# A change to a kernel

A Trainium2 kernel in Tile. Each change is traced through the code before it is run; then its result is given, and at the end why.

## The inputs

From the reference program:

~~~python
kernel_name = 'mk_conv_seq_d4_conv_nhwc64_59bde8'
~~~

The reference program's inputs, by name, type and shape:

~~~text
x: float32 [4, 64, 64, 64]
L0_conv_Wq: float32 [64, 64]
L0_conv_bq: float32 [64]
L0_conv_Wk: float32 [64, 64]
L0_conv_bk: float32 [64]
L0_conv_Wv: float32 [64, 64]
L0_conv_bv: float32 [64]
L0_conv_gamma: float32 [1]
L1_conv_w_theta: float32 [64, 8]
L1_conv_w_phi: float32 [64, 8]
L1_conv_w_g: float32 [64, 32]
L1_conv_w_o: float32 [32, 64]
L1_conv_b_o: float32 [64]
L1_conv_u_theta: float32 [8]
L1_conv_u_phi: float32 [8]
L1_conv_u_g: float32 [32]
L1_conv_u_o: float32 [64]
L1_conv_sigma: float32 []
L2_conv_gn_w: float32 [64]
L2_conv_gn_b: float32 [64]
L2_conv_Wq: float32 [64, 64]
L2_conv_bq: float32 [64]
L2_conv_Wk: float32 [64, 64]
L2_conv_bk: float32 [64]
L2_conv_Wv: float32 [64, 64]
L2_conv_bv: float32 [64]
L2_conv_Wp: float32 [64, 64]
L2_conv_bp: float32 [64]
L3_conv_gamma: float32 [64]
L3_conv_beta: float32 [64]
L3_conv_wq: float32 [64, 64]
L3_conv_bq: float32 [64]
L3_conv_wk: float32 [64, 64]
L3_conv_bk: float32 [64]
L3_conv_wv: float32 [64, 64]
L3_conv_bv: float32 [64]
L3_conv_wp: float32 [64, 64]
L3_conv_bp: float32 [64]
~~~

## The kernel

This version passes the check below. Parts that the changes do not touch are left out, as marked.

~~~python
from contextlib import ExitStack
import concourse.bass as bass
import concourse.tile as tile
from concourse import mybir
from concourse.bass import ds
from concourse.masks import make_identity
FP = mybir.dt.float32
I32 = mybir.dt.int32
AF = mybir.ActivationFunctionType
ALU = mybir.AluOpType
AX = mybir.AxisListType
PSUM = bass.MemoryType.PSUM
SUM_MIN, SUM_MAX = 1e-25, 1e30
def general_path(tc: tile.TileContext, a: dict, out: bass.AP):
    ctx = ExitStack()
    with ctx:
        nc = tc.nc
        x = a["x"]
        B, H, W, C = x.shape
        N = H * W
        P = 128
        NB = N // P
        CH = 1024
        NCH = N // CH
        const = ctx.enter_context(tc.tile_pool(name="const", bufs=1))
        small = ctx.enter_context(tc.tile_pool(name="small", bufs=4))
        xin_p = ctx.enter_context(tc.tile_pool(name="xin", bufs=2))
        xa_p = ctx.enter_context(tc.tile_pool(name="xa", bufs=2))
        qk_p = ctx.enter_context(tc.tile_pool(name="qk", bufs=1))
        v_p = ctx.enter_context(tc.tile_pool(name="v", bufs=2))
        p_p = ctx.enter_context(tc.tile_pool(name="p", bufs=9))
        pt_p = ctx.enter_context(tc.tile_pool(name="pt", bufs=3))
        o_p = ctx.enter_context(tc.tile_pool(name="o", bufs=2))
        ps_s = ctx.enter_context(tc.tile_pool(name="ps_s", bufs=2, space=PSUM))
        ps_t = ctx.enter_context(tc.tile_pool(name="ps_t", bufs=2, space=PSUM))
        ps_o = ctx.enter_context(tc.tile_pool(name="ps_o", bufs=2, space=PSUM))
        def s_tile():
            return ps_s.tile([P, CH], FP, tag="s", name="s")
        def t_tile():
            return ps_t.tile([P, 512], FP, tag="t", name="t")
        def o_tile():
            return ps_o.tile([P, 512], FP, tag="o", name="o")
        def load_x(b):
            t = xin_p.tile([P, NB, C], FP, tag="xin", name="xin")
            half = NB // 2
            src = x[b].rearrange("h w c -> (h w) c").rearrange("(t p) c -> p t c", p=P)
            nc.sync.dma_start(t[:, :half, :], src[:, :half, :])
            nc.sync.dma_start(t[:, half:, :], src[:, half:, :])
            return t
        xin = load_x(0)
        def ctile(shape, name):
            return const.tile(shape, FP, tag=name, name=name)
        def column(dst, src):
            nc.scalar.dma_start(dst, src.rearrange("(c o) -> c o", o=1))
        def rows(dst, src):
            nc.scalar.dma_start(dst, src.partition_broadcast(dst.shape[0]))
        ident = ctile([P, P], "ident")
        make_identity(nc, ident)
        ones = ctile([C, C], "ones")
        nc.gpsimd.memset(ones, 1.0)
        avg2 = ctile([C, C], "avg2")
        nc.gpsimd.memset(avg2, 1.0 / (2 * N))
        avg3 = ctile([C, 8, C // 8], "avg3")
        nc.gpsimd.memset(avg3, 1.0 / (C // 8 * N))
        for base, mult in ((0, 1), (C // 8 - 1, -1)):
            nc.gpsimd.affine_select(
                out=avg3, in_=avg3, compare_op=ALU.is_ge, fill=0.0, base=base,
                pattern=[[-mult * (C // 8), 8], [0, C // 8]], channel_multiplier=mult,
            )
        avg3 = avg3.rearrange("p g j -> p (g j)")
        def twice(name, src):
            t = ctile([C, 2, C], name)
            for i in range(2):
                nc.scalar.dma_start(t[:, i, :], src)
            return t.rearrange("p i f -> p (i f)")
        def column_twice(name, src):
            t = ctile([P, 1], name)
            for i in range(2):
                column(t[i * C : (i + 1) * C, :], src)
            return t
# ... lines 81 to 132 left out
            def col(name):
                return ctile([r, 1], f"{name}_{n}")
            def inverse_norm(dst, squares):
                nc.scalar.activation(dst, squares, AF.Sqrt)
                nc.vector.tensor_scalar(dst, dst, 1e-12, None, ALU.add)
                nc.vector.reciprocal(dst, dst)
# ... lines 139 to 162 left out
        wth1, wpg1 = ctile([C, 64], "wth1"), ctile([C, 96], "wpg1")
        nc.gpsimd.memset(wth1, 0.0)
        nc.gpsimd.memset(wpg1, 0.0)
        wo1 = ctile([D2 + 1, C], "wo1")
        nc.scalar.dma_start(wo1[D2 : D2 + 1, :], a["L1_conv_b_o"].rearrange("(o c) -> o c", o=1))
# ... lines 168 to 171 left out
        def scores(dst, q, blk, k, c, kk, step):
            for i in range(2):
                r = slice(i * step, i * step + kk)
                nc.tensor.matmul(
                    dst[:, ds(i * 512, 512)],
                    q[r, ds(blk * P, P)],
                    k[r, ds(c * CH + i * 512, 512)],
                    start=True, stop=True,
                )
        def project(dst, w, rhs, m, evacuate):
            for c in range(NCH):
                s = s_tile()
                for i in range(2):
                    nc.tensor.matmul(
                        s[:m, ds(i * 512, 512)], w, rhs[:, ds(c * CH + i * 512, 512)],
                        start=True, stop=True,
                    )
                evacuate(c, dst, s)
        def biased(bias):
            def evacuate(c, dst, s):
                if c % 2 == 0:
                    nc.vector.tensor_scalar(dst[:, ds(c * CH, CH)], s, bias, None, ALU.add)
                else:
                    nc.scalar.activation(dst[:, ds(c * CH, CH)], s, AF.Identity, bias=bias)
            return evacuate
        def values(v, w, bias, rhs):
            for g in range(NB // 8):
                t = t_tile().rearrange("p (i f) -> p i f", f=C)
                for i in range(8):
                    nc.tensor.matmul(t[:, i, :], rhs[:, ds((g * 8 + i) * P, P)], w, start=True, stop=True)
                nc.vector.tensor_tensor(
                    v[:, g * 8 : g * 8 + 8, 0:C], t, bias.unsqueeze(1).to_broadcast([P, 8, C]), ALU.add
                )
        def attention(q, k, v, kk, step, nch, d, group, finish):
            units = NB * nch
            st = {}
            nms, os, on = {}, {}, {}
            late = {}
            def stage_s(u):
                blk, c = divmod(u, nch)
                if c == 0:
                    nms[blk] = small.tile([P, nch], FP, tag=f"nm{nch}", name="nm")
                s = s_tile()
                scores(s, q, blk, k, c, kk, step)
                return s
            def stage_exp(u, s):
                blk, c = divmod(u, nch)
                nm = nms[blk]
                nc.vector.tensor_reduce(nm[:, c : c + 1], s, AX.X, ALU.max, negate=True)
                p = p_p.tile([P, CH], FP, tag="p", name="p")
                nc.scalar.activation(p, s, AF.Exp, bias=nm[:, c : c + 1])
                return p
            def stage_t(u, p):
                pt = pt_p.tile([P, 8, P], FP, tag="pt", name="pt")
                for h in range(2):
                    t = t_tile().rearrange("p (i f) -> p i f", f=P)
                    for i in range(4):
                        nc.tensor.transpose(t[:, i, :], p[:, ds((4 * h + i) * P, P)], ident)
                    if h == 0:
                        nc.vector.tensor_copy(pt[:, 0:4, :], t)
                    else:
                        nc.scalar.copy(pt[:, 4:8, :], t)
                return pt
            def stage_av(u, pt):
                blk, c = divmod(u, nch)
                if c == 0:
                    os[blk] = o_tile()
# ... lines 239 to 243 left out
                if c == nch - 1:
                    combine(blk, o)
                    g, i = divmod(blk, group)
                    if i == group - 1:
                        late.setdefault(u + 4, []).append(g)
            def combine(blk, o):
                nm = nms.pop(blk)
                del os[blk]
                g, i = divmod(blk, group)
                if i == 0:
                    on[g] = o_p.tile([P, group, d], FP, tag=f"on{d}", name="on")
                if nch == 1:
                    total = o[:, 0, :]
                else:
                    least = small.tile([P, 1], FP, tag="least", name="least")
                    nc.vector.tensor_reduce(least, nm, AX.X, ALU.min)
                    wgt = small.tile([P, nch], FP, tag="wgt", name="wgt")
                    nc.scalar.activation(wgt, nm, AF.Exp, bias=least, scale=-1.0)
                    ow = small.tile([P, nch, d], FP, tag="ow", name="ow")
                    nc.vector.tensor_tensor(
                        ow, o, wgt.unsqueeze(2).to_broadcast([P, nch, d]), ALU.mult
                    )
                    total = small.tile([P, d], FP, tag="total", name="total")
                    nc.vector.tensor_reduce(total, ow.rearrange("p c f -> p f c"), AX.X, ALU.add)
                rz = small.tile([P, 1], FP, tag="rz", name="rz")
                nc.vector.reciprocal(rz, total[:, d - 1 : d])
                nc.vector.tensor_scalar(on[g][:, i, :], total, rz, None, ALU.mult)
            for u in range(units + 6):
                if u < units:
                    s = stage_s(u)
                if 0 <= u - 1 < units:
                    st["pt", u - 1] = stage_t(u - 1, st.pop(("p", u - 1)))
                if u < units:
                    st["p", u] = stage_exp(u, s)
                if 0 <= u - 2 < units:
                    stage_av(u - 2, st.pop(("pt", u - 2)))
                for g in late.pop(u - 2, ()):
                    finish(g, on.pop(g))
            assert not late and not on
        def transposed(o, d, name):
            t = t_tile()
            for i in range(4):
                nc.tensor.transpose(t[:d, ds(i * P, P)], o[:, i, :], ident)
            oT = o_p.tile([d, 512], FP, tag=name, name=name)
            nc.scalar.copy(oT, t[:d, :])
            return oT
        def big(name):
            return qk_p.tile([P, N], FP, tag=name, name=name)
        def xa(name):
            return xa_p.tile([C, N], FP, tag="xa", name=name)
        def layer0(xin):
            xT = xa("x0")
            for g in range(NB // 4):
                t = t_tile()
                for i in range(4):
                    nc.tensor.transpose(t[:C, ds(i * P, P)], xin[:, g * 4 + i, :], ident)
                (nc.vector.tensor_copy if g % 2 else nc.scalar.copy)(xT[:, ds(g * 512, 512)], t[:C, :])
            q, k = big("q"), big("k")
            project(q, wq0, xT, P, biased(bq0))
            project(k, wk0, xT, P, biased(bk0))
            v = v_p.tile([P, NB, C + 1], FP, tag="v", name="v0")
            values(v, wv0, bv0, xT)
            acc = [o_tile(), o_tile(), t_tile(), t_tile()]
            LAG = 6
            ps, vs, nms, zs = {}, {}, {}, {}
            for u in range(NB * NCH + LAG):
                if u < NB * NCH:
                    i, c = divmod(u, NCH)
                    if c == 0:
                        nms[i] = small.tile([P, NCH], FP, tag="nm0", name="nm0")
                        zs[i] = small.tile([P, NCH], FP, tag="z0", name="z0")
# ... lines 315 to 318 left out
                    p = ps[u] = p_p.tile([P, CH], FP, tag="p", name="p")
                    nc.scalar.activation(p, s, AF.Exp, bias=nm[:, c : c + 1], accum_out=z[:, c : c + 1])
                    if c == NCH - 1:
                        least = small.tile([P, 1], FP, tag="least", name="least")
                        nc.vector.tensor_reduce(least, nm, AX.X, ALU.min)
                        wgt = small.tile([P, NCH], FP, tag="wgt", name="wgt")
                        nc.scalar.activation(wgt, nm, AF.Exp, bias=least, scale=-1.0)
                        nc.vector.tensor_tensor(z, z, wgt, ALU.mult)
                        rz = small.tile([P, 1], FP, tag="rz", name="rz")
                        nc.vector.tensor_reduce(rz, z, AX.X, ALU.add)
                        nc.vector.reciprocal(rz, rz)
                        nc.vector.tensor_scalar(wgt, wgt, rz, None, ALU.mult)
                        vs[i] = o_p.tile([P, NCH, C], FP, tag="vs", name="vs")
                        nc.gpsimd.tensor_tensor(
                            vs[i],
                            v[:, i, 0:C].unsqueeze(1).to_broadcast([P, NCH, C]),
                            wgt.unsqueeze(2).to_broadcast([P, NCH, C]),
                            ALU.mult,
                        )
                        del nms[i], zs[i]
                if u >= LAG:
                    i, c = divmod(u - LAG, NCH)
                    p = ps.pop(u - LAG)
                    for h in range(2):
                        nc.tensor.matmul(
                            acc[c][h * C : (h + 1) * C, :], vs[i][:, c, :], p[:, ds(h * 512, 512)],
                            start=(i == 0), stop=(i == NB - 1),
                        )
            x1 = xa("x1")
            for c in range(NCH):
                for h in range(2):
                    cols = ds(c * CH + h * 512, 512)
                    nc.vector.scalar_tensor_tensor(
                        x1[:, cols], acc[c][h * C : (h + 1) * C, :], gamma0, xT[:, cols], ALU.mult, ALU.add
                    )
            return x1
        def layer1(x1):
            q, k = big("q"), big("k")
            def plain(c, dst, s):
                (nc.vector.tensor_copy if c % 2 else nc.scalar.copy)(dst[:64, ds(c * CH, CH)], s[:64, :])
            def pooled(c, dst, s):
                nc.vector.tensor_reduce(
                    dst[:96, ds(c * (CH // 4), CH // 4)].rearrange("p (a b) -> p a b", b=W // 2),
                    s[:96, :].rearrange("p (a i b j) -> p a b i j", i=2, b=W // 2, j=2),
                    AX.XY, ALU.max,
                )
            project(q, wth1, x1, 64, plain)
            project(k, wpg1, x1, 96, pooled)
            M = N // 4
            g = v_p.tile([P, M // P, D2 + 1], FP, tag="g", name="g1")
            nc.gpsimd.memset(g[:, :, D2 : D2 + 1], 1.0)
            t = t_tile().rearrange("p (i f) -> p i f", f=D2)
            for i in range(M // P):
# ... lines 372 to 374 left out
            def finish(i, o):
                oT = transposed(o, D2 + 1, "oT1")
                cols = ds(i * 512, 512)
                t = t_tile()
                nc.tensor.matmul(t[:C, :], wo1, oT, start=True, stop=True)
                nc.vector.scalar_tensor_tensor(
                    x2[:, cols], t[:C, :], sigma1, x1[:, cols], ALU.mult, ALU.add
                )
            attention(q, k, g, D8, 32, 1, D2 + 1, 4, finish)
            return x2
        def inverse_deviation(dst, var, eps):
            nc.vector.tensor_scalar(dst, var, eps, None, ALU.add)
            nc.scalar.activation(dst, dst, AF.Sqrt)
            nc.vector.reciprocal(dst, dst)
        def layer2(x2):
            G = C // 2
            xc, sq = big("q"), big("k")
            grouped = lambda ap: ap.rearrange("p (g r) -> p g r", g=G)
            stat = small.tile([C, G], FP, tag="stat2", name="stat2")
            mean = small.tile([C, G], FP, tag="mean2", name="mean2")
# ... lines 395 to 398 left out
            nc.vector.tensor_tensor(
                grouped(xc[:C, :]), grouped(x2),
                mean.unsqueeze(2).to_broadcast([C, G, N // G]), ALU.subtract,
            )
            nc.scalar.activation(sq[:C, :], xc[:C, :], AF.Square)
            stat = small.tile([C, G], FP, tag="stat2", name="stat2")
# ... lines 405 to 407 left out
            rstd = small.tile([C, G], FP, tag="rstd2", name="rstd2")
            inverse_deviation(rstd, t[:C, :G], 1e-5)
            fac = small.tile([C, C], FP, tag="fac2", name="fac2")
            nc.vector.tensor_tensor(
                fac.rearrange("p (g j) -> p g j", j=2), gw2.rearrange("p (g j) -> p g j", j=2),
                rstd.unsqueeze(2).to_broadcast([C, G, 2]), ALU.mult,
            )
            xn = xa("xn2").rearrange("p (h c) -> p h c", c=H)
            xnc = xn.rearrange("p h c -> p c h")
            nc.vector.tensor_tensor(
                xnc, xc[:C, :].rearrange("p (c h) -> p c h", h=W),
                fac.unsqueeze(2).to_broadcast([C, H, W]), ALU.mult,
            )
            nc.vector.tensor_tensor(xn, xn, gb2.unsqueeze(1).to_broadcast([C, W, H]), ALU.add)
            q, k = big("q"), big("k")
            v = v_p.tile([P, NB, H + 1], FP, tag="v", name="v2")
            nc.gpsimd.memset(v[:, :, H : H + 1], 1.0)
            for g in range(W // 4):
                t = t_tile().rearrange("p (h i f) -> p h i f", h=4, i=2)
                for i in range(4):
                    for r in range(2):
                        nc.tensor.matmul(
                            t[r * C : (r + 1) * C, i, :, :].rearrange("p i f -> p (i f)"),
                            xn[:, 4 * g + i, :], wqk2, start=True, stop=True,
                        )
                for i, dst in enumerate((q, k)):
                    nc.vector.tensor_tensor(
                        dst[:, ds(g * 4 * C, 4 * C)].rearrange("p (h f) -> p h f", f=C), t[:, :, i, :],
                        bqk2[:, i, :].unsqueeze(1).to_broadcast([P, 4, C]), ALU.add,
                    )
            xe = xn.rearrange("p (t r) c -> p r t c", r=2)
            for g in range(NB // 8):
                t = t_tile()
                for r in range(2):
                    nc.tensor.matmul(
                        t[r * C : (r + 1) * C, :], wv2, xe[:, r, 8 * g : 8 * g + 8, :], start=True, stop=True
                    )
                nc.scalar.activation(
                    v[:, 8 * g : 8 * g + 8, 0:H], t.rearrange("p (t c) -> p t c", c=H), AF.Identity, bias=bv2
                )
            x3 = xa("x3")
            view = lambda ap: ap.rearrange("p (c t r) -> p r t c", c=H, r=2)
            x2v, x3v = view(x2), view(x3)
            def finish(g, o):
                for r in range(2):
                    t = t_tile()
                    rr = slice(r * C, (r + 1) * C)
                    nc.tensor.matmul(t[:C, :], wp2[rr, :], o[rr, :, 0:H], start=True, stop=True)
                    nc.vector.scalar_tensor_tensor(
                        x3v[:, r, 8 * g : 8 * g + 8, :], t[:C, :].rearrange("p (t c) -> p t c", c=H), bp2,
                        x2v[:, r, 8 * g : 8 * g + 8, :], ALU.add, ALU.add,
                    )
            attention(q, k, v, H, H, NCH, H + 1, 8, finish)
            return x3
        def layer3(x3, dst):
            h, sq = xa("h3"), big("k")
            stat = small.tile([C, 1], FP, tag="stat3", name="stat3")
            nc.vector.tensor_reduce(stat, x3, AX.X, ALU.add)
            t = t_tile()
            nc.tensor.matmul(t[:C, 0:1], avg3, stat, start=True, stop=True)
            mean = small.tile([C, 1], FP, tag="mean3", name="mean3")
            nc.vector.tensor_copy(mean, t[:C, 0:1])
            nc.vector.tensor_scalar(h, x3, mean, None, ALU.subtract)
            stat = small.tile([C, 1], FP, tag="stat3", name="stat3")
            nc.scalar.activation(sq[:C, :], h, AF.Square, accum_out=stat)
            t = t_tile()
            nc.tensor.matmul(t[:C, 0:1], avg3, stat, start=True, stop=True)
            fac = small.tile([C, 1], FP, tag="fac3", name="fac3")
            inverse_deviation(fac, t[:C, 0:1], 1e-3)
            nc.vector.tensor_tensor(fac, fac, g3, ALU.mult)
            nc.vector.tensor_scalar(h, h, fac, b3, ALU.mult, ALU.add)
            q, k = big("q"), big("k")
            project(q, wq3, h, P, biased(bq3))
            project(k, wk3, h, P, biased(bk3))
            v = v_p.tile([P, NB, C + 1], FP, tag="v", name="v3")
            nc.gpsimd.memset(v[:, :, C : C + 1], 1.0)
            values(v, wv3, bv3, h)
            def finish(g, o):
                oT = transposed(o, C + 1, "oT3")
                t = t_tile().rearrange("p (i f) -> p i f", f=C)
                for i in range(4):
                    nc.tensor.matmul(t[:, i, :], oT[:, ds(i * P, P)], wp3, start=True, stop=False)
                    nc.tensor.matmul(
                        t[:, i, :], h[:, ds((g * 4 + i) * P, P)], ident[:C, :C], start=False, stop=True
                    )
                y = o_p.tile([P, 4, C], FP, tag="y", name="y")
                nc.vector.tensor_copy(y, t[:, 0:4, :])
                nc.sync.dma_start(dst[:, g * 4 : g * 4 + 4, :], y)
            attention(q, k, v, C, C, NCH, C + 1, 4, finish)
        nc.vector.tensor_scalar(wq3, wq3, 0.125, None, ALU.mult)
        nc.vector.tensor_scalar(bq3, bq3, 0.125, None, ALU.mult)
        for b in range(B):
            here = xin
            if b + 1 < B:
                xin = load_x(b + 1)
            dst = out[b].rearrange("h w c -> (h w) c").rearrange("(t p) c -> p t c", p=P)
            layer3(layer2(layer1(layer0(here))), dst)
def fast_path(tc: tile.TileContext, a: dict, out: bass.AP, bad):
    nc = tc.nc
    x = a["x"]
    B, H, W, C = x.shape
    N = H * W
    P = 128
    W2 = W // 2
    S = N // 2
    NC = S // 512
    NB = N // P
    D8, D2 = C // 8, C // 2
    ctx = ExitStack()
    pool = lambda name, bufs, **kw: ctx.enter_context(tc.tile_pool(name=name, bufs=bufs, **kw))
    const, small = pool("const", 1), pool("small", 4)
    xin_p, xa_p, qk_p, v_p = pool("xin", 2), pool("xa", 3), pool("qk", 1), pool("v", 2)
    p_p, z_p, o_p = pool("p", 10), pool("z", 2), pool("o", 2)
    ps_s, ps_a = pool("ps_s", 2, space=PSUM), pool("ps_a", 4, space=PSUM)
    def s_tile():
        return ps_s.tile([P, 1024], FP, tag="s", name="s")
    def a_tile(name):
        return ps_a.tile([P, 512], FP, tag="a", name=name)
    def tokens(ap):
        return ap.rearrange("(k r) (i w) c -> r w k i c", r=4, i=2)
    def load_x(b):
        t = xin_p.tile([P, NB // 2, 2, C], FP, tag="xin", name="xin")
        src = tokens(x[b])
        for r in range(4):
            for i in range(2):
                nc.sync.dma_start(t[r * W2 : (r + 1) * W2, :, i, :], src[r, :, :, i, :])
        return t
    def ctile(shape, name):
        return const.tile(shape, FP, tag=name, name=name)
    load = nc.scalar.dma_start
    def column(name, src, reps=2):
        t = ctile([P, 1], name)
        n = P // reps
        for i in range(reps):
            load(t[i * n : (i + 1) * n, :], src.rearrange("(c o) -> c o", o=1))
        return t
    def rows(dst, src):
        load(dst, src.partition_broadcast(dst.shape[0]))
    def diagonal(name, src):
        t = ctile([P, P], name)
        nc.gpsimd.memset(t, 0.0)
        for i in range(2):
            load(t[i * C : (i + 1) * C, i * C : (i + 1) * C], src)
        return t
    def fourfold(name, src):
        t = ctile([P, P], name)
        for i in range(2):
            for j in range(2):
                load(t[i * C : (i + 1) * C, j * C : (j + 1) * C], src)
        return t
    xin = load_x(0)
    ident = ctile([P, P], "ident")
    make_identity(nc, ident)
    ones = ctile([P, P], "ones")
    nc.gpsimd.memset(ones, 1.0)
    ok = ctile([P, 512], "ok")
    nc.gpsimd.memset(ok, 1.0)
    wq0, wk0, wv0 = fourfold("wq0", a["L0_conv_Wq"]), diagonal("wk0", a["L0_conv_Wk"]), diagonal("wv0", a["L0_conv_Wv"])
    bq0, bk0 = column("bq0", a["L0_conv_bq"]), column("bk0", a["L0_conv_bk"])
    bv0 = ctile([P, C], "bv0")
    rows(bv0, a["L0_conv_bv"])
    gamma0 = ctile([P, 1], "gamma0")
    rows(gamma0, a["L0_conv_gamma"])
    avg2 = ctile([P, P], "avg2")
    nc.gpsimd.memset(avg2, 1.0 / (2 * N))
    avg16 = ctile([P, 16, D8], "avg16")
    nc.gpsimd.memset(avg16, 1.0 / (D8 * N))
    for base, mult in ((0, 1), (D8 - 1, -1)):
        nc.gpsimd.affine_select(
            out=avg16, in_=avg16, compare_op=ALU.is_ge, fill=0.0, base=base,
            pattern=[[-mult * D8, 16], [0, D8]], channel_multiplier=mult,
        )
    avg3 = ctile([P, 2, 8, D8], "avg3")
    for i in range(2):
        nc.gpsimd.tensor_tensor(avg3[:, i, :, :], avg16[:, 0:8, :], avg16[:, 8:16, :], ALU.add)
    avg3 = avg3.rearrange("p i g j -> p (i g j)")
    sigma1 = ctile([P, 1], "sigma1")
    rows(sigma1, a["L1_conv_sigma"])
    bo1 = column("bo1", a["L1_conv_b_o"])
    nc.vector.tensor_tensor(bo1, bo1, sigma1, ALU.mult)
    gw2, gb2 = ctile([P, C], "gw2"), ctile([P, C], "gb2")
    rows(gw2, a["L2_conv_gn_w"])
    rows(gb2, a["L2_conv_gn_b"])
    bq2, bk2 = ctile([P, C], "bq2"), ctile([P, C], "bk2")
    rows(bq2, a["L2_conv_bq"])
    rows(bk2, a["L2_conv_bk"])
    nc.vector.tensor_scalar(bq2, bq2, 0.125, None, ALU.mult)
    bv2, bp2 = column("bv2", a["L2_conv_bv"]), column("bp2", a["L2_conv_bp"])
    wq3, wk3, wv3 = diagonal("wq3", a["L3_conv_wq"]), fourfold("wk3", a["L3_conv_wk"]), diagonal("wv3", a["L3_conv_wv"])
    wp3 = diagonal("wp3", a["L3_conv_wp"])
    bq3, bk3, bp3 = column("bq3", a["L3_conv_bq"]), column("bk3", a["L3_conv_bk"]), column("bp3", a["L3_conv_bp"])
    bv3 = ctile([P, C], "bv3")
    rows(bv3, a["L3_conv_bv"])
    g3, b3 = column("g3", a["L3_conv_gamma"]), column("b3", a["L3_conv_beta"])
    nc.vector.tensor_scalar(wq3, wq3, 0.125, None, ALU.mult)
    nc.vector.tensor_scalar(bq3, bq3, 0.125, None, ALU.mult)
    wl2 = ctile([C, 4, 2, C], "wl2")
    for i, n in enumerate(("Wq", "Wk", "Wv", "Wp")):
        for j in range(2):
            load(wl2[:, i, j, :], a["L2_conv_" + n])
    wt = a_tile("wt").rearrange("p (i f) -> p i f", f=C)
    for i in range(4):
        nc.tensor.transpose(wt[:, i, :], wl2[:, i, :, :].rearrange("p j f -> p (j f)"), ident[:C, :C])
    w2 = ctile([P, 4, C], "w2")
    nc.vector.tensor_copy(w2, wt[:, 0:4, :])
    nc.vector.tensor_scalar(w2[:, 0, :], w2[:, 0, :], 0.125, None, ALU.mult)
    wqk2 = w2[:, 0:2, :].rearrange("p i f -> p (i f)")
    wv2, wp2 = w2[:, 2, :], w2[:, 3, :]
    def spectral(n, dsts, factor=None):
# ... lines 617 to 622 left out
        def col(name):
            return ctile([P, 1], f"{name}_{n}")
        def inverse_norm(dst, squares):
            nc.scalar.activation(dst, squares, AF.Sqrt)
            nc.vector.tensor_scalar(dst, dst, 1e-12, None, ALU.add)
            nc.vector.reciprocal(dst, dst)
# ... lines 629 to 649 left out
        if factor is not None:
            nc.vector.tensor_tensor(rs, rs, factor, ALU.mult)
        for dst, part, cols in dsts:
            nc.vector.tensor_scalar(dst, w[part, cols], rs[part, :], None, ALU.mult)
    wth1, wpg1 = ctile([P, P], "wth1"), ctile([P, P], "wpg1")
    wo1 = [ctile([P, P], f"wo1_{e}") for e in range(2)]
    for t in (wth1, wpg1, *wo1):
        nc.gpsimd.memset(t, 0.0)
    every = slice(0, P)
    half = lambda i: slice(i * C, (i + 1) * C)
    quarter = lambda q: slice(q * 32, q * 32 + 32)
    spectral("theta", [(wth1[half(q % 2), q * 32 : q * 32 + D8], half(q % 2), slice(0, D8)) for q in range(4)])
    spectral("phi", [(wpg1[:, q * 32 : q * 32 + D8], every, slice(0, D8)) for q in range(4)])
    spectral("g", [(wpg1[:, q * 32 + D8 : q * 32 + 2 * D8], every, slice(q * D8, q * D8 + D8)) for q in range(4)])
    spectral(
        "o",
        [(wo1[q // 2][quarter(q), half(q % 2)], quarter(q), slice(0, C)) for q in range(4)],
        factor=sigma1,
    )
    def evacuate(i, dst, src, bias=None):
        if i % 2:
            if bias is None:
                nc.vector.tensor_copy(dst, src)
            else:
                nc.vector.tensor_scalar(dst, src, bias, None, ALU.add)
        elif bias is None:
            nc.scalar.copy(dst, src)
        else:
            nc.scalar.activation(dst, src, AF.Identity, bias=bias)
    def chunk(c):
        return ds(c * 512, 512)
    def project_stacked(dst, w, rhs, bias, odd):
        for j in range(NC // 2):
            s = s_tile()
            for i in range(2):
                nc.tensor.matmul(s[:, chunk(i)], w, rhs[:, chunk(2 * j + i)], start=True, stop=True)
            evacuate(j + odd, dst[:, ds(j * 1024, 1024)], s, bias)
    def project_twice(dst, w, rhs, bias, odd):
        for c in range(NC):
            s = s_tile()
            for i in range(2):
                nc.tensor.matmul(s[:, chunk(i)], w[half(i), :], rhs[half(i), chunk(c)], start=True, stop=True)
            evacuate(c + odd, dst[:, :, chunk(c)], s.rearrange("p (i f) -> p i f", i=2), bias)
    def values(v, w, rhs, bias):
        for g in range(2):
            s = s_tile()
            for k in range(8):
                nc.tensor.matmul(s[:, ds(k * P, P)], rhs[:, ds((g * 8 + k) * P, P)], w, start=True, stop=True)
            nc.vector.tensor_tensor(
                v[:, g * 16 : g * 16 + 16, :], s.rearrange("p (k f) -> p k f", f=C),
                bias.unsqueeze(1).to_broadcast([P, 16, C]), ALU.add,
            )
    def in_range(r, width):
        o, t = ok[:, 0:width], o_p.tile([P, 512], FP, tag="holds", name="holds")[:, 0:width]
        for bound, holds in ((1.0 / SUM_MAX, ALU.is_ge), (1.0 / SUM_MIN, ALU.is_le)):
            nc.gpsimd.tensor_scalar(t, r, bound, None, holds)
            nc.gpsimd.tensor_tensor(o, o, t, ALU.mult)
    def xa(name):
        return xa_p.tile([P, S], FP, tag="xa", name=name)
    def twofold(name):
        return qk_p.tile([P, 2, S], FP, tag=name, name=name)
    def pipeline(n, lag, first, then, hooks):
        for u in range(0, n + lag, 2):
            for i in (u, u + 1):
                if i < n:
                    first(i)
            for i in (u - lag, u - lag + 1):
                if 0 <= i < n:
                    then(i)
                    for f in hooks.pop(i, ()):
                        f()
        for u in sorted(hooks):
            for f in hooks[u]:
                f()
    def layer0(xin):
        xT = xa("x0")
        for g in range(NC):
            t = a_tile("t")
            for i in range(4):
                nc.tensor.transpose(t[:, ds(i * P, P)], xin[:, g * 4 + i, :, :].rearrange("p i c -> p (i c)"), ident)
            evacuate(g, xT[:, chunk(g)], t)
        q, k = twofold("q"), qk_p.tile([P, S], FP, tag="ks", name="k")
        project_twice(q, wq0, xT, bq0, 0)
        project_stacked(k, wk0, xT, bk0, 0)
        v = v_p.tile([P, NB, C], FP, tag="v", name="v")
        values(v, wv0, xT, bv0)
        acc = [a_tile("acc") for _ in range(NC)]
        rz = z_p.tile([P, NB], FP, tag="rz", name="rz")
        ps, vs, zs = {}, {}, {}
        def first(u):
            m, c = divmod(u, NC)
            if c == 0:
                zs[m] = small.tile([P, NC], FP, tag="z0", name="z0")
            s = s_tile()
            for i in range(2):
                nc.tensor.matmul(
                    s[:, chunk(i)], q[half(i), m % 2, ds(m // 2 * P, P)], k[half(i), chunk(c)],
                    start=True, stop=True,
                )
            p = ps[u] = p_p.tile([P, 1024], FP, tag="p", name="p")
            nc.scalar.activation(p, s, AF.Exp, accum_out=zs[m][:, c : c + 1])
            if c == NC - 1:
                z = small.tile([P, 1], FP, tag="zsum", name="zsum")
                nc.vector.tensor_reduce(z, zs.pop(m), AX.X, ALU.add)
                nc.vector.reciprocal(rz[:, m : m + 1], z)
                vs[m] = o_p.tile([P, C], FP, tag="vs", name="vs")
                nc.vector.tensor_scalar(vs[m], v[:, m, :], rz[:, m : m + 1], None, ALU.mult)
        def then(u):
            m, c = divmod(u, NC)
            p = ps.pop(u)
            for i in range(2):
                nc.tensor.matmul(
                    acc[c][half(i), :], vs[m], p[:, chunk(i)], start=(m == 0), stop=(m == NB - 1)
                )
        pipeline(NB * NC, 6, first, then, {})
        in_range(rz, NB)
        x1 = xa("x1")
        for c in range(NC):
            nc.vector.scalar_tensor_tensor(x1[:, chunk(c)], acc[c], gamma0, xT[:, chunk(c)], ALU.mult, ALU.add)
        return x1
    def layer1(x1):
        th = qk_p.tile([P, S], FP, tag="ks", name="th")
        project_stacked(th, wth1, x1, None, 0)
        M = N // 4
        pg = qk_p.tile([P, M], FP, tag="pg", name="pg")
        for c in range(NC):
            s = s_tile()
            for i in range(2):
                nc.tensor.matmul(s[:, chunk(i)], wpg1[half(i), :], x1[half(i), chunk(c)], start=True, stop=True)
            nc.vector.tensor_reduce(
                pg[:, ds(c * 256, 256)].rearrange("p (a b) -> p a b", b=16),
                s.rearrange("p (a i b j) -> p a b i j", i=2, b=16, j=2), AX.XY, ALU.max,
            )
        g = v_p.tile([P, M // P, 4, D8], FP, tag="g", name="g")
        s = s_tile()
        for k in range(M // P):
            nc.tensor.transpose(s[:, ds(k * P, P)], pg[:, ds(k * P, P)], ident)
        nc.vector.tensor_copy(g, s.rearrange("p (k q f) -> p k q f", q=4, f=32)[:, :, :, D8 : 2 * D8])
        x2 = xa("x2")
        NK = M // P
        ps, accs, zaccs = {}, {}, {}
        def first(u):
            j, k = divmod(u // 2, NK)
            e = u % 2
            s = s_tile()
            for i in range(2):
                r = slice((2 * e + i) * 32, (2 * e + i) * 32 + D8)
                nc.tensor.matmul(s[:, chunk(i)], pg[r, ds(k * P, P)], th[r, chunk(2 * j + e)], start=True, stop=True)
            p = ps[u] = p_p.tile([P, 1024], FP, tag="p", name="p")
            nc.scalar.activation(p, s, AF.Exp)
            if k == 0:
                if e == 0:
                    zaccs[j] = z_p.tile([P, 2, 1024], FP, tag="zacc", name="zacc")
                nc.vector.tensor_copy(zaccs[j][:, e, :], p)
            else:
                nc.vector.tensor_tensor(zaccs[j][:, e, :], zaccs[j][:, e, :], p, ALU.add)
        def then(u):
            j, k = divmod(u // 2, NK)
            e = u % 2
            if k == 0 and e == 0:
                accs[j] = a_tile("acc")
            p = ps.pop(u)
            for i in range(2):
                nc.tensor.matmul(
                    accs[j][quarter(2 * e + i), :], g[:, k, :, :].rearrange("p q f -> p (q f)"), p[:, chunk(i)],
                    start=(k == 0), stop=(k == NK - 1),
                )
        def finish(j):
            z = a_tile("zt")
            for q in range(4):
                nc.tensor.matmul(
                    z[quarter(q), :], ones[:, 0:32], zaccs[j][:, q // 2, chunk(q % 2)], start=True, stop=True
                )
            r = o_p.tile([P, 512], FP, tag="r", name="r")
            nc.vector.reciprocal(r, z)
            in_range(r, 512)
            o = o_p.tile([P, 512], FP, tag="o", name="o")
            nc.vector.tensor_tensor(o, accs.pop(j), r, ALU.mult)
            for e in range(2):
                t = a_tile("t")
                nc.tensor.matmul(t, wo1[e], o, start=True, stop=True)
                c = chunk(2 * j + e)
                nc.vector.scalar_tensor_tensor(x2[:, c], t, bo1, x1[:, c], ALU.add, ALU.add)
        pipeline(4 * NK, 2, first, then, {2 * NK - 1 + 4: [lambda: finish(0)], 4 * NK: [lambda: finish(1)]})
        return x2
    def attention(q, k, v, finish):
        ps, accs, zaccs = {}, {}, {}
        def first(u):
            c, j = divmod(u, NB)
            s = s_tile()
            for i in range(2):
                for e in range(2):
                    nc.tensor.matmul(
                        s[half(e), chunk(i)], k[half(i), j % 2, ds(j // 2 * P + e * C, C)], q(i, c),
                        start=True, stop=True,
                    )
            p = ps[u] = p_p.tile([P, 1024], FP, tag="p", name="p")
            nc.scalar.activation(p, s, AF.Exp)
            if j == 0:
                zaccs[c] = z_p.tile([P, 1024], FP, tag="zacc", name="zacc")
                nc.vector.tensor_copy(zaccs[c], p)
            else:
                nc.vector.tensor_tensor(zaccs[c], zaccs[c], p, ALU.add)
        def then(u):
            c, j = divmod(u, NB)
            if j == 0:
                accs[c] = [a_tile("acc") for _ in range(2)]
            p = ps.pop(u)
            for e in range(2):
                for i in range(2):
                    nc.tensor.matmul(
                        accs[c][e][half(i), :], v[half(e), j, :], p[half(e), chunk(i)],
                        start=(j == 0), stop=(j == NB - 1),
                    )
        def normalise(c):
            z = s_tile()[:, 0:512]
            for i in range(2):
                nc.tensor.matmul(z[half(i), :], ones[:, 0:C], zaccs[c][:, chunk(i)], start=True, stop=True)
            r = o_p.tile([P, 512], FP, tag="r", name="r")
            nc.vector.reciprocal(r, z)
            in_range(r, 512)
            o = o_p.tile([P, 512], FP, tag="o", name="o")
            acc = accs.pop(c)
            nc.scalar.copy(o, acc[0])
            nc.vector.tensor_tensor(o, o, acc[1], ALU.add)
            nc.vector.tensor_tensor(o, o, r, ALU.mult)
            hold[c] = o
        hold = {}
        hooks = {}
        for c in range(NC):
            end = c * NB + NB - 1
            hooks.setdefault(end + 2, []).append(lambda c=c: normalise(c))
            for d, f in enumerate(finish):
                hooks.setdefault(end + 4 + 2 * d, []).append(lambda c=c, f=f: f(c, hold))
        pipeline(NC * NB, 2, first, then, hooks)
    def inverse_deviation(dst, var, eps):
        nc.vector.tensor_scalar(dst, var, eps, None, ALU.add)
        nc.scalar.activation(dst, dst, AF.Sqrt)
        nc.vector.reciprocal(dst, dst)
    def layer2(x2):
        G = H // 2
        xc, sq = xa("xc"), qk_p.tile([P, S], FP, tag="ks", name="sq")
        grouped = lambda ap: ap.rearrange("p (g r) -> p g r", g=G)
        small_tile = lambda name: small.tile([P, G], FP, tag=name, name=name)
# ... lines 894 to 898 left out
        nc.vector.tensor_tensor(
            grouped(xc), grouped(x2), mean.unsqueeze(2).to_broadcast([P, G, S // G]), ALU.subtract
        )
        nc.scalar.activation(sq, xc, AF.Square)
# ... lines 903 to 908 left out
        fac = small.tile([P, G, 2], FP, tag="fac2", name="fac2")
        nc.vector.tensor_tensor(
            fac, gw2.rearrange("p (g j) -> p g j", j=2), rstd.unsqueeze(2).to_broadcast([P, G, 2]), ALU.mult
        )
        xn = xa("xn").rearrange("p (w h) -> p w h", h=H)
        nc.vector.tensor_tensor(
            xn.rearrange("p w h -> p h w"), xc.rearrange("p (h w) -> p h w", w=W2),
            fac.rearrange("p g j -> p (g j)").unsqueeze(2).to_broadcast([P, H, W2]), ALU.mult,
        )
        nc.vector.tensor_tensor(xn, xn, gb2.unsqueeze(1).to_broadcast([P, W2, H]), ALU.add)
        q, k = twofold("q"), twofold("k")
        for g in range(W2 // 4):
            s = s_tile().rearrange("p (i w j f) -> p i w j f", i=2, w=4, j=2)
            for w in range(4):
                for i in range(2):
                    for d in range(2):
                        nc.tensor.matmul(
                            s[half(d), i, w, :, :].rearrange("p j f -> p (j f)"),
                            xn[half(i), 4 * g + w, :], wqk2[half(i), :], start=True, stop=True,
                        )
            for j, (dst, bias) in enumerate(((q, bq2), (k, bk2))):
                for i in range(2):
                    nc.vector.tensor_tensor(
                        dst[:, i, ds(g * 256, 256)].rearrange("p (w f) -> p w f", f=C), s[:, i, :, j, :],
                        bias.unsqueeze(1).to_broadcast([P, 4, C]), ALU.add,
                    )
        v = v_p.tile([P, NB // 2, 2, H], FP, tag="v", name="v")
        xe = xn.rearrange("p (t e) h -> p e t h", e=2)
        for g in range(2):
            s = s_tile()
            for i in range(2):
                for e in range(2):
                    nc.tensor.matmul(
                        s[half(e), chunk(i)], wv2[half(i), :], xe[half(i), e, 8 * g : 8 * g + 8, :],
                        start=True, stop=True,
                    )
# ... lines 945 to 951 left out
        def turn(c, hold):
            o = hold.pop(c)
            t = a_tile("t")
            for i in range(4):
                nc.tensor.transpose(t[:, ds(i * P, P)], o[:, ds(i * P, P)], ident)
            hold[c] = oT = o_p.tile([P, 4, 2, H], FP, tag="oT", name="oT")
            nc.scalar.copy(oT, t.rearrange("p (t i h) -> p t i h", t=4, i=2))
        def last(c, hold):
            oT = hold.pop(c)
            for e in range(2):
                t = a_tile("t")
                for i in range(2):
                    nc.tensor.matmul(t[half(i), 0:256], wp2[half(e), :], oT[half(e), :, i, :], start=True, stop=True)
                nc.vector.scalar_tensor_tensor(
                    x3v[:, e, 4 * c : 4 * c + 4, :], t[:, 0:256].rearrange("p (t h) -> p t h", h=H), bp2,
                    x2v[:, e, 4 * c : 4 * c + 4, :], ALU.add, ALU.add,
                )
        attention(
            lambda i, c: q[half(i), i, chunk(c)], k, v.rearrange("p t i h -> p (t i) h"), [turn, last]
        )
        return x3
    def layer3(x3, dst):
        h, sq = xa("h3"), qk_p.tile([P, S], FP, tag="ks", name="sq")
        col = lambda name: small.tile([P, 1], FP, tag=name, name=name)
# ... lines 976 to 989 left out
        q, k = qk_p.tile([P, S], FP, tag="ks", name="q"), twofold("k")
        project_stacked(q, wq3, h, bq3, 0)
        project_twice(k, wk3, h, bk3, 0)
        v = v_p.tile([P, NB, C], FP, tag="v", name="v")
        values(v, wv3, h, bv3)
        def project(c, hold):
            o = hold.pop(c)
            t = a_tile("t")
            nc.tensor.matmul(t, wp3, o, start=True, stop=True)
            hold[c] = y = o_p.tile([P, 512], FP, tag="y", name="y")
            nc.vector.scalar_tensor_tensor(y, t, bp3, h[:, chunk(c)], ALU.add, ALU.add)
        def store(c, hold):
            y = hold.pop(c)
            t = a_tile("t")
            for i in range(4):
                nc.tensor.transpose(t[:, ds(i * P, P)], y[:, ds(i * P, P)], ident)
            yT = o_p.tile([P, 4, 2, C], FP, tag="yT", name="yT")
            nc.scalar.copy(yT, t.rearrange("p (k i c) -> p k i c", k=4, i=2))
            for r in range(4):
                for i in range(2):
                    nc.sync.dma_start(
                        dst[r, :, 4 * c : 4 * c + 4, i, :], yT[r * W2 : (r + 1) * W2, :, i, :]
                    )
        attention(lambda i, c: q[half(i), chunk(c)], k, v, [project, store])
    for b in range(B):
        here = xin
# ... lines 1016 to 1018 left out
    least = small.tile([P, 1], FP, tag="least", name="least")
# ... lines 1020 to 1025 left out
def conv_seq_kernel(tc: tile.TileContext, a: dict, out: bass.AP):
    nc = tc.nc
    with tc.tile_pool(name="flag", bufs=1) as flag:
        bad = flag.tile([1, 1], I32, name="bad")
        fast_path(tc, a, out, bad)
        n_bad = nc.values_load(bad[0:1, 0:1], min_val=0, max_val=128, skip_runtime_bounds_check_because="it is a count of 128 partitions")
        with tc.If(n_bad > 0):
            general_path(tc, a, out)
_INS = [
# ... lines 1035 to 1042 left out
def kernel(**inputs):
# ... lines 1044 to 1050 left out
    for name in _INS:
# ... lines 1052 to 1055 left out
        args[name] = nc.dram_tensor(
# ... lines 1057 to 1059 left out
    out = nc.dram_tensor("out_0_dram", shape, FP, kind="ExternalOutput").ap()
# ... lines 1061 to 1065 left out
~~~

## The check

Each version is built for the chip and then run in the instruction-level simulator with its race detector on. The run must end, and the outputs must be finite and agree with the reference within bounds. A version can fail by a data race, a semaphore race, a deadlock, NaN or inf, wrong values, a read of memory that it has not written, or a refusal by the build. The simulator fills memory that was never written with NaN and refuses most reads of bytes that still belong to an earlier tile. Tile gives a tile its slot at its first write; tiles of one tag take their slots in the order in which the code first writes them, while other ready work may be reordered; a deadlock over slots is found when the kernel is built.

## Change 1, to the kernel above

~~~diff
--- before.py
+++ after.py
@@ -518,6 +518,7 @@
     const, small = pool("const", 1), pool("small", 4)
     xin_p, xa_p, qk_p, v_p = pool("xin", 2), pool("xa", 3), pool("qk", 1), pool("v", 2)
     p_p, z_p, o_p = pool("p", 10), pool("z", 2), pool("o", 2)
+    vs_p, vu_p = pool("vs", 4), pool("vu", 1)
     ps_s, ps_a = pool("ps_s", 2, space=PSUM), pool("ps_a", 4, space=PSUM)
     def s_tile():
         return ps_s.tile([P, 1024], FP, tag="s", name="s")
@@ -742,26 +743,42 @@
                 zs[m] = small.tile([P, NC], FP, tag="z0", name="z0")
             s = s_tile()
             for i in range(2):
-                nc.tensor.matmul(
-                    s[:, chunk(i)], q[half(i), m % 2, ds(m // 2 * P, P)], k[half(i), chunk(c)],
-                    start=True, stop=True,
-                )
+                for e in range(2):
+                    nc.tensor.matmul(
+                        s[half(e), chunk(i)], q[half(i), m % 2, ds(m // 2 * P + e * C, C)], k[half(i), chunk(c)],
+                        start=True, stop=True,
+                    )
             p = ps[u] = p_p.tile([P, 1024], FP, tag="p", name="p")
             nc.scalar.activation(p, s, AF.Exp, accum_out=zs[m][:, c : c + 1])
             if c == NC - 1:
                 z = small.tile([P, 1], FP, tag="zsum", name="zsum")
                 nc.vector.tensor_reduce(z, zs.pop(m), AX.X, ALU.add)
                 nc.vector.reciprocal(rz[:, m : m + 1], z)
-                vs[m] = o_p.tile([P, C], FP, tag="vs", name="vs")
+                vs[m] = vs_p.tile([P, C], FP, tag="vs", name="vs")
                 nc.vector.tensor_scalar(vs[m], v[:, m, :], rz[:, m : m + 1], None, ALU.mult)
-        def then(u):
-            m, c = divmod(u, NC)
-            p = ps.pop(u)
-            for i in range(2):
-                nc.tensor.matmul(
-                    acc[c][half(i), :], vs[m], p[:, chunk(i)], start=(m == 0), stop=(m == NB - 1)
-                )
-        pipeline(NB * NC, 6, first, then, {})
+        def add(t, e):
+            m = 2 * t // NC
+            w = vs[m][half(e), :]
+            if e == 1 or t == 0:
+                w = vu_p.tile([P, C], FP, tag="vu", name="vu")[half(e), :]
+                nc.gpsimd.tensor_copy(w, vs[m][half(e), :])
+            for c in (2 * t % NC, 2 * t % NC + 1):
+                p = ps[2 * t + c % 2]
+                for i in range(2):
+                    nc.tensor.matmul(
+                        acc[c][half(i), :], w, p[half(e), chunk(i)],
+                        start=(m == 0 and e == 0), stop=(m == NB - 1 and e == 1),
+                    )
+                    yield
+        pairs = NB * NC // 2
+        for t in range(pairs + 4):
+            if t < pairs:
+                first(2 * t)
+                first(2 * t + 1)
+            lower = add(t - 3, 0) if 0 <= t - 3 < pairs else iter(())
+            upper = add(t - 4, 1) if 0 <= t - 4 < pairs else iter(())
+            for row_tile in (upper, lower, lower, upper) * 2:
+                next(row_tile, None)
         in_range(rz, NB)
         x1 = xa("x1")
         for c in range(NC):
~~~

### Trace

1. The diff, hunk by hunk.
- Hunk 1: new SBUF pools `vs_p` (tag "vs", 4 slots) and `vu_p` (tag "vu", 1 slot), tiles `[P, C]` fp32.
- Hunk 2a: each score matmul is split by `e` into `s[half(e), chunk(i)]`, with `q` columns `m // 2 * P + e * C`, width `C`.
- Hunk 2b: `vs[m]` moves from `o_p` to `vs_p`.
- Hunk 2c: `then` becomes the generator `add(t, e)`, contracting over `half(e)` only into `acc[c][half(i), :]`, with a GpSimd copy into a "vu" tile when `e == 1 or t == 0`.
- Hunk 2d: `pipeline(NB * NC, 6, ...)` becomes a loop over `t` interleaving `upper` and `lower`; `ps.pop` becomes a lookup.

2. Sizes. `values` covers `v` as 2 × 16 blocks, so NB = 32, N = 4096, S = 2048, NC = 4, C = 64, `pairs` = 64. `ps_s` holds 2 × 2 banks and `ps_a` 4 × 1; the four `acc` tiles take one bank each. The new pools add 5 × 256 bytes per partition.

3. Score matmuls. For i = 1, e = 0, m = 5: stationary `q[64:128, 1, 256:320]`, moving `k[64:128, chunk(c)]`, output `s[0:64, 512:1024]`. Both operands start at partition 64; the output is 512 columns. With e = 1, columns 320:384 go to partitions 64:128, the layout of the old matmul. Row tile `i` writes bank `chunk(i)` of `s`, so the two row tiles use different banks; the two `e` matmuls cover different quadrants, so neither `start=True` clears the other's bits.

4. Indices in `add`. `m = 2 * t // NC` = t // 2. For t = 0, c = 0, 1 and `ps[0]`, `ps[1]`; for t = 1, c = 2, 3 and `ps[2]`, `ps[3]`; for t = 63, m = 31 and `ps[126]`, `ps[127]`, whose `divmod(u, 4)` is (31, 2), (31, 3). `vs[m]` is written in trip 2m + 1; `add(2m, 0)` runs in trip 2m + 3, after it. The order of eight `next` calls is U, L, L, U, U, L, L, U: four each, equal to the four yields of a generator.

5. Accumulation flags. `start=(m == 0 and e == 0)` falls on `add(0, 0)` in trip 3 (`acc[0]`, `acc[1]`) and `add(1, 0)` in trip 4 (`acc[2]`, `acc[3]`), once per `half(i)`. The matching e = 1 parts follow in trips 4 and 5. The Trainium skill, page "TensorE: Matmul & The Clock Gate", states that matmuls start and end in program order, so each start precedes its accumulations. Both halves of the 128-row contraction are summed, which reproduces the old value.

6. Does tag "p" (10 slots) deadlock? Trip t writes p[2t], p[2t+1], needing the slots of p[2t−10], p[2t−9], pair t − 5. Its last reader is `add(t - 5, 1)`, issued in trip t − 1. Pairs t − 4 to t are live: 10 tiles, an exact fit. Tag "vs": `vs[m]` lives from trip 2m + 1 to trip 2m + 5, so at most 3 of 4 slots are held.

7. Does tag "vu" (1 slot) deadlock? Trip 3: `add(0, 0)` writes a tile in partitions 0:64 and reads it four times in that trip. Trip 4: `add(0, 1)` takes the next tile, `add(1, 0)` takes none since t = 1, e = 0. Every later trip allocates one tile, for `upper` only, and its readers precede the next allocation. No cycle forms. Each tile is read only in the `half(e)` the copy wrote; the copy is SBUF to SBUF on equal partitions, legal for GpSimd, and it is ordered after the Vector write of `vs[m]` as a tracked dependency.

8. Row tiles against banks. `acc[c]` is now written by two row tiles: e = 0 (operands from partition 0) and e = 1 (from partition 64), both to `acc[c][half(i), :]`, the same bank and quadrants. The Trainium skill, page "PSUM — Partial Sum Buffer", states that different row tiles must not access one bank at the same time and that software has to synchronise them. Tile gives two TensorE writes only queue order for this. Within one trip `lower` (t − 3) and `upper` (t − 4) have opposite parity: trip 4 sends U to `acc[0]`, `acc[1]` and L to `acc[2]`, `acc[3]`; trip 5 swaps. No bank is shared inside a trip.

9. Lower then upper on one bank. Trip 3 writes `acc[0]`, `acc[1]` from row tile 0; trip 4 writes them from row tile 64. The upper matmuls read the new "vu" tile, whose copy needs the single slot, which is released once the readers of the previous "vu" tile have completed. In trip 3 those readers are the four matmuls of `add(0, 0)`, which is the effect of `t == 0`; that pair is ordered by completion.

10. The same question for a middle trip. Trip 4 issues U1, L1, L2, U2, U3, L3, L4, U4, with L1, L2 on `acc[2]` and L3, L4 on `acc[3]`. U4 is the last reader of the "vu" tile. The copy of trip 5 waits for U4 to complete, and U1 of trip 5 (`acc[2]`, row tile 64) waits for the copy. Since matmuls end in program order, completion of U4 implies completion of L1 to L4. This holds for trips 4 to 66; trip 67 has only `add(63, 1)`, whose copy waits on U4 of trip 66. The argument uses the written order U4 after L4; ready work may be reordered by the scheduler, and no printed line pins U4 behind L4, since they share no tile.

11. Upper then lower on one bank. Trip 4 writes `acc[0]`, `acc[1]` from row tile 64; trip 5 writes them from row tile 0 through `add(2, 0)`, with `w = vs[1][half(0), :]`, no copy. What orders L1 of trip 5 after U1 to U4 of trip 4? It is written after U1 of trip 5, which waits for the copy, which waits for all four upper matmuls of trip 4. In written order L1 starts after U1, so the pair is closed by the leading `upper` in `(upper, lower, lower, upper)`. However, L1 reads only `vs[1]` and `ps[4]`, both ready earlier, and depends on trip 4 only through `acc[0]`. While U1 stalls on the slot release and GpSimd copy, L1 is ready work that may be placed ahead of U1, directly behind U4 or U2 of trip 4. Then `acc[0]` or `acc[1]` gets writes from row tiles 64 and 0 with only queue order between them. The score matmuls of trip 5 wait on activations that do not follow from those upper matmuls; their "p" slot belongs to pair 0, read by trip 4's U matmuls, but that gates the activation, not L1.

12. After the loop, `scalar_tensor_tensor` reads each whole `acc[c]`, a tracked cross-engine dependency, and all 128 partitions were written. Lines 1016 to 1018 and 1020 to 1025 are left out and untouched by the diff.

13. Weighing. Values, flags, slot counts and operands check out in steps 3 to 7. The exposed point is the same-bank pair of row tiles. It is closed only if TensorE keeps the written order; the check allows ready work to be reordered, and step 11 shows a lower matmul that is ready on every trip while the leading upper matmul stalls on `vu`, with no dependency holding it back. This fault is not certain on every schedule, but it has 60 or so chances to occur. Forecast: a PSUM bank conflict on an `acc` tile between row tiles is the likeliest first failure, with a pass as the alternative.

Verdict before the run: it fails with a data race (chance of passing: 42 in 100).

### Result

The version failed with a data race.

~~~text
PsumBankConflict: PSUM bank conflict (core 0): PE WRITE(acc_464) and the earlier PE WRITE(acc_464) both use PSUM bank 6, partitions 0-31, and nothing orders them: the earlier instruction is PE instruction #1045 and engine PE is only synchronized with PE instructions through #1036. PSUM collision: two Tensor Engine matmuls from different row tiles (stationary operands at SBUF partitions 64 and 0, tiling mode 64x64) write the same PSUM bank quadrant (partitions 0-63 and 0-63) without ordering. The PE array runs different row tiles of one tiling mode concurrently; on trn2 this is NRT error 1004 (PSUM_COLLISION) at 4 or more fp32 columns per matmul and silently wrong sums at 1-2 columns.
Prior Instruction I-2153 :  PE Matmult wait:S[Pool_49]>=80 out=[dt.float32@acc_464_set:[[512, 64], [1, 512]]] in=[dt.float32@p_2029_set+65536:[[1024, 64], [1, 512]], dt.float32@vu_2151_set+4096:[[64, 64], [1, 64]]] start_tensor_calc=False stop_tensor_calc=False tile_size=(64, 64) tile_position=(64, 0) 
Current Instruction I-2164 :  PE Matmult out=[dt.float32@acc_464_set:[[512, 64], [1, 512]]] in=[dt.float32@p_2083_set:[[1024, 64], [1, 512]], dt.float32@vs_2095_set:[[64, 64], [1, 64]]] start_tensor_calc=False stop_tensor_calc=False tile_size=(64, 64) tile_position=(0, 0) 
~~~

## Trying a fix

Step 11 found it: prior I-2153 is U1 of trip 63, PE #1045, and I-2164 is L1 of trip 64, both on `acc[2]`. Synchronisation through #1036 shows L1 preceding trip 64's copy-gated U1. Lower needs the slot wait too: one shared "vu" tile per trip.

~~~diff
--- before.py
+++ after.py
@@ -757,10 +757,8 @@
                 vs[m] = vs_p.tile([P, C], FP, tag="vs", name="vs")
                 nc.vector.tensor_scalar(vs[m], v[:, m, :], rz[:, m : m + 1], None, ALU.mult)
-        def add(t, e):
+        def add(t, e, vu):
             m = 2 * t // NC
-            w = vs[m][half(e), :]
-            if e == 1 or t == 0:
-                w = vu_p.tile([P, C], FP, tag="vu", name="vu")[half(e), :]
-                nc.gpsimd.tensor_copy(w, vs[m][half(e), :])
+            w = vu[half(e), :]
+            nc.gpsimd.tensor_copy(w, vs[m][half(e), :])
             for c in (2 * t % NC, 2 * t % NC + 1):
                 p = ps[2 * t + c % 2]
@@ -776,6 +774,7 @@
                 first(2 * t)
                 first(2 * t + 1)
-            lower = add(t - 3, 0) if 0 <= t - 3 < pairs else iter(())
-            upper = add(t - 4, 1) if 0 <= t - 4 < pairs else iter(())
+            vu = vu_p.tile([P, C], FP, tag="vu", name="vu") if t >= 3 else None
+            lower = add(t - 3, 0, vu) if 0 <= t - 3 < pairs else iter(())
+            upper = add(t - 4, 1, vu) if 0 <= t - 4 < pairs else iter(())
             for row_tile in (upper, lower, lower, upper) * 2:
                 next(row_tile, None)
~~~

Both row tiles of a trip read copies in one "vu" tile, and its single slot passes on only after all eight matmuls of the previous trip complete. Any reordering therefore leaves accumulations of neighbouring trips ordered, while the two halves of one trip stay free on different banks. Space is unchanged and the slot chain runs forward, so no cycle appears. The remaining risk is a hidden fault later in the kernel. Chance of passing: 86 in 100.

The patched version passed the check.

The run confirms that the race on `acc` is gone; the patched version was not run on a chip. The patch cures the fault: the order that it adds between trips covers what the shared banks need. Given up is the direct read of `vs[m]`: `lower` now waits for a copy too. The forecast's "all eight matmuls of the previous trip" fails for trip 3, which has four.

## Why change 1 failed

Different row tiles of one tiling mode that write one PSUM bank and quadrant need software synchronisation, by the message and the Trainium skill, page "PSUM — Partial Sum Buffer". Before the change, `then` contracted over the full height of `vs[m]`, so no two row tiles wrote one `acc` bank.

On trn2 an overlap at 512 columns raises error 1004 by the message and that page (not run).

The trace in hindsight. Step 11 decided it and holds. The hoisting was only a possibility there; the instruction numbers show that it happened, which settles the doubt in step 13. The pair occurs 62 times, upper in trips 4 to 65. The report comes at trip 64, the first without score matmuls.

The doubt of step 10, U4 not pinned behind L4, is not settled by the message. The patched version removes it, since all matmuls of a trip read one single-slot tile. No deciding step rested on left-out lines.

To carry over. When matmuls from different row tiles write one PSUM bank and quadrant, check each direction (here lower then upper, and upper then lower) for a wait that keeps the later matmul behind the completion of the earlier one, such as a wait for its own operands. A wait on a neighbouring matmul written earlier holds it only where something keeps the two in that order, because ready work may be reordered.
